# A change to a kernel

A Trainium2 kernel in raw Bass. Each change is traced through the code before it is run; then its result is given, and at the end why.

## The inputs

From the reference program:

~~~python
kernel_name = 'mk_adaln_d1_jaxref_r8_327db2'
_drawn_inputs = setup_inputs
def setup_inputs(seed: int=0):
    np.random.seed(seed)
    _w = jnp.asarray
    def _L0_attn_setup():
        import jax, jax.numpy as jnp
        import numpy as np
        N_HEADS = 16
        PALACE_PERIOD = 8
        def _palace_mask(T, inter_palace_weight):
            idx = jnp.arange(T) % PALACE_PERIOD
            intra = idx[:, None] == idx[None, :]
            w = jax.nn.sigmoid(inter_palace_weight)
            return jnp.where(intra, jnp.float32(1.0), w)
        key = jax.random.key(seed)
        B, T, D = (2, 256, 128)
        x = jax.random.normal(key, (B, T, D), dtype=jnp.float32)
        inter_palace_weight = jnp.array(0.1, dtype=jnp.float32)
        return {'x': x, 'inter_palace_weight': inter_palace_weight}
    _L0_attn_in = _L0_attn_setup()
    def _L0_ffn_setup():
        import jax, jax.numpy as jnp
        import numpy as np
        B, L, D = (2, 256, 128)
        E = 15
        H = D * 1
        K = 3
        T = 1.0
        key = jax.random.key(seed)
        ks = jax.random.split(key, 12)
        s = 0.02
        return {'x': jax.random.normal(ks[0], (B, L, D), dtype=jnp.float32), 'router_W': jax.random.normal(ks[1], (D, E), dtype=jnp.float32) * s, 'router_b': jnp.zeros((E,), dtype=jnp.float32), 'sW1': jax.random.normal(ks[2], (D, H), dtype=jnp.float32) * s, 'sb1': jnp.zeros((H,), dtype=jnp.float32), 'sW2': jax.random.normal(ks[3], (H, D), dtype=jnp.float32) * s, 'sb2': jnp.zeros((D,), dtype=jnp.float32), 'eW1': jax.random.normal(ks[4], (E, D, H), dtype=jnp.float32) * s, 'eb1': jnp.zeros((E, H), dtype=jnp.float32), 'eW2': jax.random.normal(ks[5], (E, H, D), dtype=jnp.float32) * s, 'eb2': jnp.zeros((E, D), dtype=jnp.float32)}
    _L0_ffn_in = _L0_ffn_setup()
    _L0_c = _w((lambda *s: np.random.randn(*s).astype(np.float32) * 0.05)(2, 128))
    _L0_wmod = _w((lambda *s: np.random.randn(*s).astype(np.float32) * 0.05)(128, 6 * 128) * 128 ** (-0.5))
    _d = {'L0_attn_x': _L0_attn_in['x'], 'L0_attn_inter_palace_weight': _L0_attn_in['inter_palace_weight'], 'L0_ffn_router_W': _L0_ffn_in['router_W'], 'L0_ffn_router_b': _L0_ffn_in['router_b'], 'L0_ffn_sW1': _L0_ffn_in['sW1'], 'L0_ffn_sb1': _L0_ffn_in['sb1'], 'L0_ffn_sW2': _L0_ffn_in['sW2'], 'L0_ffn_sb2': _L0_ffn_in['sb2'], 'L0_ffn_eW1': _L0_ffn_in['eW1'], 'L0_ffn_eb1': _L0_ffn_in['eb1'], 'L0_ffn_eW2': _L0_ffn_in['eW2'], 'L0_ffn_eb2': _L0_ffn_in['eb2'], 'L0_c': _L0_c, 'L0_wmod': _L0_wmod}
    _x0 = _d['L0_attn_x']
    _d['L0_attn_x'] = jax.random.normal(jax.random.fold_in(jax.random.key(seed), 1), (2, 1024, 128), dtype=_x0.dtype)
    del _x0
    return _d
def setup_inputs(seed=0):
    import zlib
    import numpy as np
    out = dict(_drawn_inputs(seed))
    spreads = {'L0_ffn_router_b': (0.0, 0.8),
     'L0_ffn_sb1': (0.0, 0.8),
     'L0_ffn_sb2': (0.0, 0.287),
     'L0_ffn_eb1': (0.0, 0.8),
     'L0_ffn_eb2': (0.0, 0.8)}
    factors = {'L0_ffn_router_W': 8.0,
     'L0_ffn_sW1': 7.359,
     'L0_ffn_sW2': 5.814,
     'L0_ffn_eW1': 8.0,
     'L0_ffn_eW2': 8.0}
    for name, (base, spread) in spreads.items():
        noise = np.random.default_rng([zlib.crc32(name.encode()), seed]).standard_normal(out[name].shape)
        drawn = base * np.exp(spread * noise) if base else spread * noise
        out[name] = jnp.asarray(drawn.astype(out[name].dtype))
    for name, factor in factors.items():
        out[name] = (out[name] * factor).astype(out[name].dtype)
    return out
~~~

## The kernel

This version passes the check below. Parts that the changes do not touch are left out, as marked.

~~~python
from contextlib import ExitStack
import concourse.bass as bass
from concourse import mybir
F32 = mybir.dt.float32
BF16 = mybir.dt.bfloat16
I32 = mybir.dt.int32
U32 = mybir.dt.uint32
ALU = mybir.AluOpType
ACT = mybir.ActivationFunctionType
AX = mybir.AxisListType
RMAX = bass.bass_isa.ReduceOp.max
B, T, D = 2, 1024, 128
H, HD = 16, 8
C = 8
M = T // C
E, K = 15, 3
NT = B * T
TILES = B * C
HG = B * H
G = 4
EPS = 1e-5
SCALE = HD ** -0.5
SAFE_EXPONENT = 60.0
ROUNDING = 1.001
PARTS = 3
ROWS = PARTS * PARTS * HD
KROWS = ROWS + PARTS
NG = HG // G
KEY_LOADS, QUERY_LOADS, SHIFT_LOADS = PARTS, 1, 2
STEPS = 2 * C
ITERS = HG // G // 2
SEC = G * C + 1
# ... lines 33 to 35 left out
SLOTS = 3
CH = 512
HALVES = T // CH
FCH = T // CH
# ... lines 40 to 42 left out
def adaln_block(nc, x, ipw, router_w, router_b, sw1, sb1, sw2, sb2, ew1, eb1, ew2, eb2, cvec, wmod, out,
                force_exact=False):
    ctx = ExitStack()
    with ctx:
        def sb(name, shape, dt=F32):
            return ctx.enter_context(nc.sbuf_tensor(name, shape, dt))
        def ps(name, shape):
            return ctx.enter_context(nc.psum_tensor(name, shape, F32))
        def sem(name):
            return ctx.enter_context(nc.semaphore(name))
        x_sb = sb("x_sb", [128, C, B * D])
        h_sb = sb("h_sb", [128, C, B * D])
        attn = sb("attn", [128, C, B * D])
        hT = sb("hT", [128, NT])
        hw = sb("hw", [128, T])
        rem = sb("rem", [128, 2, T])
        part = sb("part", [128, B, PARTS, 2, T], BF16)
        keys = [sb(f"keys{j}", [KROWS, G, T], BF16) for j in range(2)]
        qry = [sb(f"qry{j}", [KROWS, G, 2, T], BF16) for j in range(2)]
        val = [sb(f"val{j}", [128, C, G, 32]) for j in range(2)]
        prob = [sb(f"prob{j}", [128, G, T]) for j in range(2)]
        oT = sb("oT", [128, T])
        rden = sb("rden", [128, C, G])
# ... lines 66 to 69 left out
        sil = sb("sil", [128, 4, B])
        silb = sb("silb", [128, B, 128])
        wm = sb("wm", [128, 6 * D])
        mod = sb("mod", [128, 5, B * D])
        modt = sb("modt", [128, B * D])
        gbT = sb("gbT", [128, 4, B])
        modT = sb("modT", [128, 3, B])
# ... lines 77 to 83 stand in the diff
        reach = sb("reach", [128, 8])
        flag = sb("flag", [128, 1], I32)
        shift = sb("shift", [128, HG, C])
        srem = sb("srem", [128, B * 128])
        spart1 = sb("spart1", [128, PARTS], BF16)
        spart = sb("spart", [128, PARTS, B * 128], BF16)
        rw = sb("rw", [128, E])
# ... lines 91 to 103 left out
        ws2 = sb("ws2", [128, D])
        bs1 = sb("bs1", [128, 1])
        free = part[:].rearrange("p b a s t -> p (b a s t)").bitcast(F32)
        cwb = [free[:, k * T:(k + 1) * T] for k in range(3)]
        cwr = [free[0:1, (3 + k) * T:(4 + k) * T] for k in range(3)]
        cwT = rem[0:E]
        hid = prob[0][:].rearrange("p q (a t) -> p (q a) t", t=CH)
# ... lines 111 to 116 stand in the diff
        shift_d = nc.dram_tensor("shift_d", (PARTS, HG, T), BF16, kind="Internal").ap()
        cw_d = nc.dram_tensor("cw_d", (B, E, T), F32, kind="Internal").ap()
        ld_c = sem("ld_c")
        ld_wm = sem("ld_wm")
        ld_x = [sem("ld_x0"), sem("ld_x1")]
        ld_ffn = sem("ld_ffn")
        consts = sem("consts")
# ... lines 124 to 131 left out
        reach_ok = sem("reach_ok")
        z_ok = sem("z_ok")
        h_ok = sem("h_ok")
        hmod_ok = sem("hmod_ok")
        hT_mm = sem("hT_mm")
        hT_ok = sem("hT_ok")
        hw_ok = sem("hw_ok")
# ... lines 139 to 145 stand in the diff
        ex_max = sem("ex_max")
        ex_seq = sem("ex_seq")
        shiftT_mm = sem("shiftT_mm")
        spart_ok = sem("spart_ok")
# ... lines 150 to 155 stand in the diff
        pv_done = sem("pv_done")
        evac = sem("evac")
        norm_done = sem("norm_done")
        h2T_mm = sem("h2T_mm")
        h2T_ok = sem("h2T_ok")
        logit_mm = sem("logit_mm")
# ... lines 162 to 179 left out
        dve_seq = sem("dve_seq")
        pool_seq = sem("pool_seq")
        block = ctx.enter_context(nc.Block())
        def uses(last=False, first=False):
            extra = {H2T_AT: "h2T", LOGIT_AT: "logit", CWT_AT: "cwT"} if last else {}
            told = []
            for j in range(2):
                section = [("score", j, u // G, u % G) for u in range(G * C)]
                section.insert(OUT_AT, ("none" if first and j == 0 else "turn", j, 0, 0))
                told += section
            for at in sorted(extra):
                told.insert(at, (extra[at], 0, 0, 0))
            return told
        FIRST, MIDDLE, LAST = uses(first=True), uses(), uses(last=True)
        def fill_count(it, r, body):
            return BODY * it - (0 if body is FIRST else 1) + sum(u[0] != "none" for u in body[:r + 1])
        def exp_count(it, units):
            return G * STEPS * it + units
        def pv_count(it, step, half):
            return HALVES * STEPS * it - HALVES + HALVES * step + half + 1
        def evac_count(it, j, half):
            return 2 * HALVES * it - HALVES + HALVES * j + half + 1
        def norm_count(it, j):
            return 2 * it + j
        def chunk(b, m, q):
            return FALL * b + FCH * m + q
        def exact_wanted(eng):
# ... lines 207 to 224 stand in the diff
            return row.rearrange("p (n d q) -> p n d q", q=G, d=HD)
        def over_classes(row):
            return row.unsqueeze(1).broadcast_to((128, C, D))
        def cols(b):
            return slice(b * D, (b + 1) * D)
        def experts(eng, b, lo, hi, work):
            if hi - lo > 1:
                with eng.Fori(lo, hi) as i:
                    for k in range(3):
                        work(i, k)
            else:
                for k in range(3):
                    work(lo, k)
        @block.sync
        def _(sp):
            with nc.allow_non_contiguous_dma(reason="small transposed vectors"):
                sp.dma_start(cT[:], cvec.rearrange("b d -> d b")).then_inc(ld_c, 16)
                sp.dma_start(x_sb[:, :, cols(0)], x[0].rearrange("(m c) d -> m c d", c=C)).then_inc(ld_x[0], 16)
                sp.dma_start(wcol[:, 0:1], ipw.partition_broadcast(128)).then_inc(ld_c, 16)
                sp.dma_start(wm[:], wmod).then_inc(ld_wm, 16)
                sp.dma_start(x_sb[:, :, cols(1)], x[1].rearrange("(m c) d -> m c d", c=C)).then_inc(ld_x[1], 16)
                sp.dma_start(rw[:], router_w).then_inc(ld_ffn, 16)
                sp.dma_start(rb[:], router_b.partition_broadcast(128)).then_inc(ld_ffn, 16)
                sp.dma_start(b2c[:, 0:1], sb2.rearrange("(h o) -> h o", o=1)).then_inc(ld_ffn, 16)
                sp.dma_start(b2r[:], eb2).then_inc(ld_ffn, 16)
# ... lines 250 to 264 stand in the diff
                             src[:, :, 2 * T * lo:2 * T * hi].broadcast_to((PARTS, PARTS * HD, (hi - lo) * 2 * T))
                             ).then_inc(signal, 16)
            def load_shift(n, j, signal):
                for s in range(2):
                    sp.dma_start(qry[j][ROWS:KROWS, :, s], shift_d[:, bass.ds(G * n, G)]).then_inc(signal, 16)
            def load_group(it, j):
                n = 2 * it + j
                load_shift(n, j, opnd[j])
# ... lines 273 to 285 stand in the diff
                    load_queries(qry[0], n, ex_ld)
# ... lines 287 to 308 stand in the diff
                    load_group(it, j)
            def load_row(b, e, k):
                sp.dma_start(cwr[k], cw_d[b, bass.ds(e, 1), :]).then_inc(row_ld[k], 16)
            def load_weights(e, k):
                sp.dma_start(w1[k][:], ew1[e]).then_inc(w_ld[k], 16)
                sp.dma_start(w2[k][:], ew2[e]).then_inc(w_ld[k], 16)
# ... lines 315 to 334 left out
            for b in range(B):
                sp.wait_ge(y_ok, b + 1)
                sp.dma_start(out_v[b], h_sb[:, :, cols(b)]).then_inc(out_wr, 16)
            sp.wait_ge(out_wr, 16 * B)
        @block.gpsimd
        def _(pool):
            pool.sem_inc(gat_ok, RING)
# ... lines 342 to 351 left out
            for j in range(2):
                last = nc.gpsimd.memset(val[j][:, :, :, HD:HD + 1], 1.0)
            last.then_inc(consts, 1)
            for j in range(2):
                last = nc.gpsimd.memset(keys[j][:], 1.0)
            last.then_inc(consts, 1)
            def copy_values(it, j):
                at = 2 * G * HD * it + G * HD * j
                nc.gpsimd.tensor_copy(val[j][:, :, :, 0:HD],
                                      h_sb[:, :, bass.ds(at, G * HD)].rearrange("m c (d q) -> m c q d", q=G)
                                      ).then_inc(val_ok[j], 1)
# ... lines 363 to 383 stand in the diff
                    pool.wait_ge(pv_done, pv_count(it, -C if j == 0 else 0, HALVES - 1))
                    copy_values(it, j)
            def spread(b, i, k):
                pool.wait_ge(row_ld[k], 16 * (E // 3 * b + i + 1))
                pool.wait_ge(pool_seq, 3 + E * b + 3 * i + k)
                nc.gpsimd.tensor_tensor(spare[:], ones[0:1, 0:1], ones[0:1, 0:1], ALU.mult).then_inc(pool_seq, 1)
# ... lines 390 to 393 left out
            def weight(i, k):
                spread(0, i, k)
                for q in range(FCH):
# ... lines 397 to 400 left out
                    nc.gpsimd.tensor_tensor(gat[:, 2 * k + q], hid[:, 2 * k + q], cwb[k][:, q * CH:(q + 1) * CH],
# ... lines 402 to 408 left out
        def _(act):
            act.sem_inc(hid_ok, UPB)
# ... lines 411 to 420 left out
            nc.scalar.activation(modT[:].rearrange("p k b -> p (k b)"), slot[2][:, CH:CH + 3 * B],
                                 ACT.Copy).then_inc(mod_ok, 1)
            nc.scalar.activation(mod[:, 0:2], acc[:, 0:CH], ACT.Copy).then_inc(mod_ok, 1)
            act.wait_ge(mod_mm, 2)
            nc.scalar.activation(mod[:, 2:4], acc[:, CH:T], ACT.Copy).then_inc(mod_ok, 1)
            nc.scalar.activation(mod[:, 4], slot[2][:, 0:B * D], ACT.Copy).then_inc(mod_ok, 1)
            act.wait_ge(aff_ok, 1)
            for b in range(B):
                if b:
                    act.wait_ge(rem_ok, HALVES)
# ... lines 431 to 440 stand in the diff
                        nc.scalar.activation(part[:, b, 0, 1, at], hw[:, at], ACT.Copy).then_inc(cut_a, 1)
                        act.wait_ge(rem_ok, half + 1)
                        nc.scalar.activation(part[:, b, 1, 1, at], rem[:, 1, at], ACT.Copy).then_inc(cut_a, 1)
                if b == 0:
# ... lines 445 to 450 stand in the diff
                act.wait_ge(lsub, b + 1)
                nc.scalar.activation(lg[:, b, 1], lg[:, b, 0], ACT.Exp).then_inc(lexp, 1)
            def weights_to_sbuf(b, src):
                nc.scalar.activation(cwT[:, b], src[0:E, :], ACT.Copy).then_inc(cwT_ok, 1)
            def exps(it, body):
                for r, (kind, j, c, q) in enumerate(body):
                    if kind in ("none", "turn", "logit"):
                        continue
                    act.wait_ge(filled, fill_count(it, r, body))
                    if kind == "h2T":
                        h2_to_sbuf(0, slot[r % SLOTS])
                    elif kind == "cwT":
                        weights_to_sbuf(0, slot[r % SLOTS])
                    else:
                        step = C * j + c
                        if q == 0 and not (body is FIRST and step < 2):
                            act.wait_ge(pv_done, pv_count(it, step - 1, HALVES - 1))
                        nc.scalar.activation(prob[c % 2][:, q, :], slot[r % SLOTS][:], ACT.Exp,
                                             scale=SCALE).then_inc(exp_done, 1)
                    if body is LAST and r == LOGIT_AT + 4:
                        exp_logits(0)
            exps(0, FIRST)
# ... lines 473 to 475 left out
            def hidden(b, m, at, bias, after=None):
                for q in range(FCH):
# ... lines 478 to 480 left out
                    nc.scalar.activation(hid[:, at + q], up_bank[(at + q) % UPB], ACT.Relu,
                                         bias=bias).then_inc(hid_ok, 1)
            def gated(b):
                act.wait_ge(ffn_mm, b + 1)
                for q in range(FCH):
                    nc.scalar.activation(hT[:, b * T + q * CH:b * T + (q + 1) * CH], acc[:, q * CH:(q + 1) * CH],
                                         ACT.Identity, bias=gbT[:, 3, b:b + 1], scale=gbT[:, 2, b:b + 1]
# ... lines 488 to 493 left out
            h2_to_sbuf(1, slot[2])
# ... lines 495 to 500 left out
            weights_to_sbuf(1, slot[2])
# ... lines 502 to 507 left out
        def _(dve):
            seq = [0]
            v = nc.vector
            def link(ins):
                seq[0] += 1
                ins.then_inc(dve_seq, 1)
                dve.wait_ge(dve_seq, seq[0])
            dve.wait_ge(act_exp, 2)
# ... lines 516 to 527 stand in the diff
                link(v.tensor_scalar(rint[:, b, 0], var.bitcast(I32), 1, None, ALU.logical_shift_right))
                link(v.tensor_scalar(rint[:, b, 1], rint[:, b, 0], -1.0, float(0x5F3759DF), ALU.mult, ALU.add))
                link(v.tensor_copy(y, rint[:, b, 1].bitcast(F32)))
                for _ in range(3):
                    link(v.tensor_tensor(t, y, y, ALU.mult))
                    link(v.scalar_tensor_tensor(t, t, -0.5, var, ALU.mult, ALU.mult))
                    link(v.scalar_tensor_tensor(y, t, 1.5, y, ALU.add, ALU.mult))
            def normalised(src, b, reorder=False, lo=0, hi=C):
                for c in range(lo, hi):
                    z_c, x_c = h_sb[:, c, cols(b)], src[:, c, cols(b)]
                    if reorder:
                        z_c, x_c = grouped(z_c), in_groups(x_c)
                    last = v.tensor_scalar(z_c, x_c, mv[:, b, c, 0:1],
                                           rstd[:, b, 1, c:c + 1], ALU.subtract, ALU.mult)
                return last
            def modulated(b, add_row, mul_row):
                h_b = h_sb[:, :, cols(b)]
                link(v.tensor_tensor(h_b, h_b, over_classes(mod[:, mul_row, cols(b)]), ALU.mult))
                return v.tensor_tensor(h_b, h_b, over_classes(mod[:, add_row, cols(b)]), ALU.add)
            def gate(dst, tmp):
                link(v.tensor_scalar(tmp, dst, -1.0, 0.25, ALU.mult, ALU.max))
                link(v.tensor_tensor(tmp, tmp, dst, ALU.max))
                link(v.tensor_scalar(dst, dst, 0.0, 2.0, ALU.is_ge, ALU.mult))
                link(v.scalar_tensor_tensor(dst, dst, -1.0, tmp, ALU.add, ALU.mult))
            def cut(b):
                for half in range(HALVES):
                    at = slice(half * CH, (half + 1) * CH)
                    src = hT[:, b * T + half * CH:b * T + (half + 1) * CH]
                    n = HALVES * b + half
                    dve.wait_ge(hT_ok, n + 1)
                    v.tensor_copy(part[:, b, 0, 0, at], src).then_inc(cut_v, 1)
# ... lines 559 to 582 stand in the diff
            link(v.reciprocal(wcol[:, 2:3], wcol[:, 1:2]))
            v.tensor_scalar(aff[:, 1], aff[:, 0], wcol[:, 2:3], None, ALU.mult)
            v.tensor_scalar(aff[:, 2], modT[:, 0], wcol[:, 2:3], None, ALU.mult).then_inc(aff_ok, 1)
            normalised(x_sb, 0, True, 0, C // 2).then_inc(z_ok, 1)
# ... lines 587 to 592 stand in the diff
            link(v.tensor_scalar(reach[:, 2:3], reach[:, 1:2], float(HD) ** 0.5, None, ALU.mult))
            link(v.scalar_tensor_tensor(reach[:, 3:4], reach[:, 0:1], float(D) ** 0.5, reach[:, 2:3], ALU.mult, ALU.add))
            link(v.scalar_tensor_tensor(reach[:, 4:5], reach[:, 3:4], -ROUNDING, reach[:, 3:4], ALU.mult, ALU.mult))
            limit = 1.0 if force_exact else -SAFE_EXPONENT / SCALE
            v.tensor_scalar(flag[:], reach[:, 4:5], limit, None, ALU.is_lt).then_inc(flag_ok, 1)
            link(v.tensor_copy(spart1[:, 0:1], reach[:, 4:5]))
# ... lines 599 to 606 stand in the diff
            exact = exact_wanted(dve)
            with dve.If(exact > 0):
                dve.sem_inc(ex_max, C)
                with dve.Fori(0, NG) as n:
                    for u in range(G * C):
                        dve.wait_ge(ex_mm, G * C * n + u + 1)
                        v.reduce_max(shift[:].rearrange("p g c -> p (g c)")[:, bass.ds(G * C * n + u, 1)],
                                     slot[u % 2][:], AX.X, negate=True).then_inc(ex_max, 1)
                dve.wait_ge(shiftT_mm, 1)
                dve.wait_ge(shift_wr, 16)
                sT = acc[:, 0:B * 128]
                v.tensor_copy(spart[:, 0], sT).then_inc(ex_seq, 1)
                dve.wait_ge(ex_seq, 1)
                v.tensor_tensor(srem[:], sT, spart[:, 0], ALU.subtract).then_inc(ex_seq, 1)
                dve.wait_ge(ex_seq, 2)
                v.tensor_copy(spart[:, 1], srem[:]).then_inc(ex_seq, 1)
                dve.wait_ge(ex_seq, 3)
                v.tensor_tensor(spart[:, 2], srem[:], spart[:, 1], ALU.subtract).then_inc(spart_ok, 1)
# ... lines 625 to 632 left out
            def take_sums(it, j):
                for half in range(HALVES):
                    dve.wait_ge(pv_done, pv_count(it, C * j, half))
                    v.tensor_copy(oT[:, half * CH:(half + 1) * CH],
                                  acc[:, half * CH:(half + 1) * CH]).then_inc(evac, 1)
            def divide(it, j, count, src):
                dve.wait_ge(filled, count)
                sums = src[:].rearrange("m (c q k) -> m c q k", c=C, q=G)
                link(v.reciprocal(rden[:], sums[:, :, :, HD]))
                at = G * HD * (2 * it + j - 1)
                v.tensor_tensor(attn[:, :, at:at + G * HD].rearrange("m c (q d) -> m c q d", q=G),
                                sums[:, :, :, 0:HD], rden[:].unsqueeze(3).broadcast_to((128, C, G, HD)),
                                ALU.mult).then_inc(norm_done, 1)
            def residual(b):
                a = attn[:, :, cols(b)]
                link(v.tensor_tensor(a, a, over_classes(mod[:, 2, cols(b)]), ALU.mult))
                link(v.tensor_tensor(a, a, x_sb[:, :, cols(b)], ALU.add))
            def route(b, src):
                def over_tiles(row):
                    return row.unsqueeze(1).broadcast_to((128, C, E))
                def over_experts(col):
                    return col.unsqueeze(2).broadcast_to((128, C, E))
                l0, l1, l2, l3 = (lg[:, b, k] for k in range(4))
                link(v.tensor_tensor(l0, src[:, 0:16 * C].rearrange("p (t e) -> p t e", e=16)[:, :, 0:E],
                                     over_tiles(rb[:]), ALU.add))
                link(v.reduce_max(lred[:, b, 0], l0, AX.X))
                v.tensor_tensor(l0, l0, over_experts(lred[:, b, 0]), ALU.subtract).then_inc(lsub, 1)
# ... lines 660 to 663 left out
                for c in range(C):
                    last = v.max(top[:, b, c], l0[:, c])
                link(last)
                for c in range(C):
                    last = v.max_index(topi[:, b, c], top[:, b, c], l0[:, c])
                link(last)
# ... lines 670 to 675 left out
            for it in range(ITERS):
                body = FIRST if it == 0 else LAST if it == ITERS - 1 else MIDDLE
                for j in range(2):
                    if it + j == 0:
                        continue
                    take_sums(it, j)
                    r = body.index(("turn", j, 0, 0))
                    divide(it, j, fill_count(it, r, body), slot[r % SLOTS])
# ... lines 684 to 690 stand in the diff
                        r = body.index(("logit", 0, 0, 0))
                        dve.wait_ge(filled, fill_count(it, r, body))
                        route(0, slot[r % SLOTS])
            take_sums(ITERS, 0)
# ... lines 695 to 701 stand in the diff
            route(1, slot[2])
            for q in range(FCH):
                dve.wait_ge(hid_ok, UPB + chunk(1, 0, q) + 1)
                dve.wait_ge(l2_done, RING + FALL)
                v.tensor_copy(gat[:, q + 4], hid[:, q + 4]).then_inc(gat_ok, 1)
            def weight(i, k):
                dve.wait_ge(cwb_ok, E + 3 * i + k + 1)
                for q in range(FCH):
# ... lines 710 to 712 left out
                    v.tensor_tensor(gat[:, 2 * k + q], hid[:, 2 * k + q], cwb[k][:, q * CH:(q + 1) * CH],
                                    ALU.mult).then_inc(gat_ok, 1)
            experts(dve, 1, 0, E // 3, weight)
            for b in range(B):
                dve.wait_ge(y_mm, b + 1)
                v.tensor_tensor(h_sb[:, :, cols(b)], attn[:, :, cols(b)],
                                slot[b][:].rearrange("m (c d) -> m c d", c=C), ALU.add).then_inc(y_ok, 1)
        @block.tensor
        def _(pe):
            mm = nc.tensor.matmul
            def turn(dst, src, lo=0, hi=C):
                for c in range(lo, hi):
                    last = nc.tensor.transpose(dst[:, c * M:(c + 1) * M], src(c), ident[:])
                return last
            pe.sem_inc(l2_done, RING)
            pe.wait_ge(wmp_ok, 1)
            pe.wait_ge(silu_ok, 1)
            for k, w_k in enumerate((wmp[:, 0:D], wmp[:, D:2 * D], wm[:, 5 * D:6 * D])):
                mm(slot[2][:, CH + k * B:CH + (k + 1) * B], w_k, sil[:, 3], start=True, stop=True)
            def spread_modulation(dst, w, n):
                for b in range(B):
                    last = mm(dst.rearrange("p (k b d) -> p k b d", k=n, b=B)[:, :, b], silb[:, b], w,
                              start=True, stop=True)
                return last
            pe.wait_ge(silb_ok, B)
            spread_modulation(acc[:, 0:CH], wmp[:], 2).then_inc(mod_mm, 1)
            spread_modulation(acc[:, CH:T], wm[:, 2 * D:4 * D], 2)
            spread_modulation(slot[2][:, 0:B * D], wm[:, 4 * D:5 * D], 1).then_inc(mod_mm, 1)
            pe.wait_ge(consts, 2)
# ... lines 742 to 748 stand in the diff
                for half in range(HALVES):
                    lo, hi = half * CH, (half + 1) * CH
                    cuts = [(lo, hi, 1)]
                    if lo <= c * M < hi:
                        cuts = [(lo, c * M, 1), (c * M, (c + 1) * M, 0), ((c + 1) * M, hi, 1)]
                    for a, z, s in cuts:
                        if z > a:
                            last = mm(dst[:, a:z], k_c, qry[j][0:rows, q, s, a:z], start=True, stop=True)
                return last
            exact = exact_wanted(pe)
            with pe.If(exact > 0):
                pe.wait_ge(hw_ok, HALVES * B)
                with pe.Fori(0, NG) as n:
                    pe.wait_ge(ex_ld, 16 * (KEY_LOADS + QUERY_LOADS) * (n + 1))
                    for u in range(G * C):
                        pe.wait_ge(ex_max, G * C * n + u + C - 1)
                        scores(slot[u % 2], 0, u // C, u % C, ROWS).then_inc(ex_mm, 1)
                pe.wait_ge(ex_max, C * HG + C)
                pe.wait_ge(mod_ok, 4)
                for b in range(B):
                    last = nc.tensor.transpose(acc[:, b * 128:(b + 1) * 128],
                                               shift[:, b * H:(b + 1) * H].rearrange("p h c -> p (h c)"), ident[:])
                last.then_inc(shiftT_mm, 1)
                pe.wait_ge(spart_ok, 2)
            def weigh(jv, cp, half):
                for q in range(G):
                    last = mm(acc[32 * q:32 * q + 32, half * CH:(half + 1) * CH], val[jv][:, cp, q, :],
                              prob[cp % 2][:, q, half * CH:(half + 1) * CH], start=cp == 0, stop=cp == C - 1,
                              tile_position=(0, 32 * q))
                last.then_inc(pv_done, 1)
            def logits(b, dst):
                for c in range(C):
                    last = mm(dst[:, 16 * c:16 * c + E], hT[:, b * T + c * M:b * T + (c + 1) * M], rw[:],
                              start=True, stop=True)
                return last
            def turn_weights(b, dst):
                return turn(dst[0:E], lambda c: lg[:, b, 3, c])
            def free_slot(it, r, body):
                p = r - SLOTS
# ... lines 788 to 793 stand in the diff
                kind, j = body[p][0:2]
                if kind == "turn":
                    pe.wait_ge(norm_done, norm_count(it, j))
                elif kind == "h2T":
                    pe.wait_ge(h2T_ok, 1)
                elif kind == "logit":
                    pe.wait_ge(lsub, 1)
                elif kind == "cwT":
                    pe.wait_ge(cwT_ok, 1)
                else:
                    pe.wait_ge(exp_done, exp_count(it, sum(u[0] == "score" for u in body[:p + 1])))
            def attend(it, body):
                for r, (kind, j, c, q) in enumerate(body):
                    if kind == "none":
                        continue
                    dst = slot[r % SLOTS]
                    free_slot(it, r, body)
                    if kind == "turn":
                        pe.wait_ge(evac, evac_count(it, j, HALVES - 1))
                        turn(dst, lambda c: oT[:, c * M:(c + 1) * M]).then_inc(filled, 1)
                    elif kind == "h2T":
                        pe.wait_ge(h_ok, 1)
                        turn(dst, lambda c: h_sb[:, c, cols(0)]).then_inc(filled, 1)
                    elif kind == "logit":
                        pe.wait_ge(h2T_ok, 1)
                        pe.wait_ge(ld_ffn, 112)
                        logits(0, dst).then_inc(filled, 1)
                    elif kind == "cwT":
                        pe.wait_ge(cw_ok, 1)
                        turn_weights(0, dst).then_inc(filled, 1)
                    if kind != "score":
                        continue
                    if c == 0 and q == 0:
                        pe.wait_ge(opnd[j], 16 * (OPND_LOADS * (it + 1) - (QUERY_LOADS if j == 0 else 0)))
                        if body is FIRST and j == 0:
                            pe.wait_ge(first_q, 16 * 2)
                    scores(dst, j, q, c, KROWS).then_inc(filled, 1)
                    step = C * j + c
                    if q % 2 == 1 and not (body is FIRST and step == 0):
                        half, cp, jp = q // 2, (c - 1) % C, j if c else 1 - j
                        if half == 0:
                            pe.wait_ge(exp_done, exp_count(it, G * step))
                            if cp == 0:
                                pe.wait_ge(val_ok[jp], it + 1)
                        if cp == 0 and not (body is FIRST and j == 0):
# ... lines 839 to 845 stand in the diff
            attend(ITERS - 1, LAST)
            pe.wait_ge(exp_done, exp_count(ITERS, 0))
            for half in range(HALVES):
                weigh(1, C - 1, half)
            def up(b, m, at, w, fresh=False):
                for q in range(FCH):
                    n = chunk(b, m, q)
                    pe.wait_ge(hid_ok, UPB + n - q if fresh else n + 1)
                    mm(up_bank[(at + q) % UPB], w[:], hT[:, b * T + q * CH:b * T + (q + 1) * CH],
                       start=True, stop=True).then_inc(l1_done, 1)
            def down(b, m, at, w, start=False):
                for q in range(FCH):
                    pe.wait_ge(gat_ok, RING + chunk(b, m, q) + 1)
                    mm(acc[:, q * CH:(q + 1) * CH], w[:], gat[:, at + q], start=start, stop=False).then_inc(l2_done, 1)
            def loaded(b, i, k):
                pe.wait_ge(w_ld[k], 48 * (E // 3 * b + i + 1))
            def routed(b, i, k, last=False):
                if not last:
# ... lines 864 to 867 left out
            def close(b):
                for q in range(FCH):
                    last = mm(acc[:, q * CH:(q + 1) * CH], b2r[:], cwT[:, b, q * CH:(q + 1) * CH], start=False, stop=True)
                last.then_inc(ffn_mm, 1)
# ... lines 872 to 874 left out
            pe.wait_ge(evac, evac_count(ITERS, 0, HALVES - 1))
            turn(slot[2], lambda c: oT[:, c * M:(c + 1) * M]).then_inc(filled, 1)
# ... lines 877 to 881 left out
            turn(slot[2], lambda c: h_sb[:, c, cols(1)]).then_inc(h2T_mm, 1)
            experts(pe, 0, 2, 3, lambda i, k: routed(0, i, k))
            pe.wait_ge(h2T_ok, 2)
            logits(1, slot[2]).then_inc(logit_mm, 1)
            experts(pe, 0, 3, 4, lambda i, k: routed(0, i, k))
            pe.wait_ge(cw_ok, 2)
            turn_weights(1, slot[2]).then_inc(cwT_mm, 1)
            experts(pe, 0, 4, 5, lambda i, k: routed(0, i, k, last=k == 2))
# ... lines 890 to 896 left out
            experts(pe, 1, E // 3 - 1, E // 3, lambda i, k: routed(1, i, k, last=k == 2))
# ... lines 898 to 900 left out
            for b in range(B):
                pe.wait_ge(ffT_ok, FCH * (b + 1))
                turn(slot[b], lambda c: hT[:, b * T + c * M:b * T + (c + 1) * M]).then_inc(y_mm, 1)
# ... lines 904 to 906 left out
def kernel(**inputs):
# ... lines 908 to 918 left out
    out = nc.dram_tensor("out", (B, T, D), F32, kind="ExternalOutput").ap()
# ... lines 920 to 922 left out
~~~

## The check

Each version is built for the chip and then run in the instruction-level simulator with its race detector on. The run must end, and the outputs must be finite and agree with the reference within bounds. A version can fail by a data race, a semaphore race, a deadlock, NaN or inf, wrong values, a read of memory that it has not written, or a refusal by the build. The simulator fills memory that was never written with NaN and refuses most reads of bytes that still belong to an earlier tile.

## Change 1, to the kernel above

~~~diff
--- before.py
+++ after.py
@@ -77,7 +77,7 @@
         aff = sb("aff", [128, 3, B])
         wmp = sb("wmp", [128, 2 * D])
         wcol = sb("wcol", [128, 3])
-        stats = sb("stats", [128, C, 6])
+        stats = sb("stats", [128, B, C, 6])
         mv = sb("mv", [128, B, C, 2])
         rstd = sb("rstd", [128, B, 3, C])
         rint = sb("rint", [128, B, 2, C], I32)
@@ -111,6 +111,7 @@
         gat = prob[1][:].rearrange("p q (a t) -> p (q a) t", t=CH)
         slot = [ps(f"slot{k}", [128, T]) for k in range(SLOTS)]
         acc = ps("acc", [128, T])
+        z_slot = [slot[0], slot[2]]
         up_bank = [slot[0][:, 0:CH], slot[0][:, CH:T], slot[1][:, 0:CH]]
         key_d = nc.dram_tensor("key_d", (NG, PARTS, HD, G, T), BF16, kind="Internal").ap()
         qry_d = nc.dram_tensor("qry_d", (NG, PARTS, HD, G, 2, T), BF16, kind="Internal").ap()
@@ -139,7 +140,9 @@
         rem_ok = sem("rem_ok")
         cut_a = sem("cut_a")
         cut_v = sem("cut_v")
-        part_wr = [sem(f"part_wr{k}") for k in range(3)]
+        cut_p = sem("cut_p")
+        first_wr = [sem(f"first_wr{k}") for k in range(PARTS)]
+        part_wr = [sem("part_wr0"), sem("part_wr1")]
         flag_ok = sem("flag_ok")
         ex_ld = sem("ex_ld")
         ex_mm = sem("ex_mm")
@@ -150,6 +153,7 @@
         shift_wr = sem("shift_wr")
         opnd = [sem("opnd0"), sem("opnd1")]
         first_q = sem("first_q")
+        rest_go = sem("rest_go")
         val_ok = [sem("val_ok0"), sem("val_ok1")]
         filled = sem("filled")
         exp_done = sem("exp_done")
@@ -207,18 +211,24 @@
             eng.wait_ge(flag_ok, 1)
             return eng.value_load(flag[0:1, 0:1], min_val=0, max_val=1)
         OPND_LOADS = KEY_LOADS + QUERY_LOADS + SHIFT_LOADS
-        PART_WRITES = [2 * PARTS, 2 * PARTS, 2 * PARTS]
+        PART_WRITES = 2 * PARTS
         def write_part(eng, b, p, lo, hi, signal):
+            n = HALVES * b + HALVES - 1
             if b == 0:
-                eng.wait_ge(cut_v, (5, 6, 8)[p])
+                eng.wait_ge(cut_v, 3 * n + p + 1)
                 eng.wait_ge(cut_a, (3, 4, 4)[p])
             else:
-                eng.wait_ge(cut_v, 8 + (6, 7, 8)[p])
+                eng.wait_ge(cut_v, 3 * n + (2, 3, 3)[p])
+            if p == PARTS - 1:
+                eng.wait_ge(cut_p, n + 1)
             src = part[32 * lo:32 * hi, b, p]
             lo, hi = NG // B * b + lo, NG // B * b + hi
             eng.dma_start(key_d[lo:hi, p].rearrange("n d q t -> n (d q) t"), src[:, 0]).then_inc(signal, 16)
             eng.dma_start(qry_d[lo:hi, p].rearrange("n d q s t -> n (d q) (s t)"),
                           src.rearrange("f s t -> f (s t)")).then_inc(signal, 16)
+        def write_shift(eng):
+            eng.dma_start(shift_d.rearrange("p (b h) (c m) -> p b (h c) m", b=B, c=C).rearrange("p b q m -> q p b m"),
+                          spart[:].rearrange("q p (b m) -> q p b m", b=B)).then_inc(shift_wr, 16)
         def in_groups(row):
             return row.rearrange("p (n q d) -> p n d q", q=G, d=HD)
         def grouped(row):
@@ -250,15 +260,14 @@
                 sp.dma_start(ws1[:], sw1).then_inc(ld_ffn, 16)
                 sp.dma_start(ws2[:], sw2).then_inc(ld_ffn, 16)
                 sp.dma_start(bs1[:], sb1.rearrange("(h o) -> h o", o=1)).then_inc(ld_ffn, 16)
-            def write_shift():
-                sp.dma_start(shift_d.rearrange("p (b h) (c m) -> p b (h c) m", b=B, c=C).rearrange("p b q m -> q p b m"),
-                             spart[:].rearrange("q p (b m) -> q p b m", b=B)).then_inc(shift_wr, 16)
+            def load_key_part(dst, n, a, signal):
+                at = HD * PARTS * a
+                src = key_d[bass.ds(n, 1), a].rearrange("n d q t -> n d (q t)")
+                sp.dma_start(dst[at:at + PARTS * HD].rearrange("k q t -> k (q t)"),
+                             src.broadcast_to((PARTS, HD, G * T))).then_inc(signal, 16)
             def load_keys(dst, n, signal):
                 for a in range(PARTS):
-                    at = HD * PARTS * a
-                    src = key_d[bass.ds(n, 1), a].rearrange("n d q t -> n d (q t)")
-                    sp.dma_start(dst[at:at + PARTS * HD].rearrange("k q t -> k (q t)"),
-                                 src.broadcast_to((PARTS, HD, G * T))).then_inc(signal, 16)
+                    load_key_part(dst, n, a, signal)
             def load_queries(dst, n, signal, lo=0, hi=G):
                 src = qry_d[bass.ds(n, 1)].rearrange("n p d q s t -> n (p d) (q s t)")
                 sp.dma_start(dst[0:ROWS, lo:hi].rearrange("k q s t -> k (q s t)"),
@@ -273,13 +282,16 @@
                 load_keys(keys[j], n, opnd[j])
                 load_queries(qry[j], n, opnd[j])
             for p in range(PARTS):
-                write_part(sp, 0, p, 0, 1, part_wr[0])
-            sp.wait_ge(spart_ok, 1)
-            write_shift()
+                write_part(sp, 0, p, 0, 1, first_wr[p])
+            def wait_first_parts(n):
+                for p in range(n):
+                    sp.wait_ge(first_wr[p], 32)
             exact = exact_wanted(sp)
             with sp.If(exact > 0):
-                for wr, n in zip(part_wr, PART_WRITES):
-                    sp.wait_ge(wr, 16 * n)
+                sp.sem_inc(rest_go, 1)
+                wait_first_parts(PARTS)
+                for b in range(B):
+                    sp.wait_ge(part_wr[b], 16 * PART_WRITES)
                 with sp.Fori(0, NG) as n:
                     sp.wait_ge(ex_max, G * C * n + C)
                     load_keys(keys[0], n, ex_ld)
@@ -287,22 +299,24 @@
                 sp.wait_ge(ex_max, C * HG + C)
                 sp.wait_ge(shift_wr, 16)
                 sp.wait_ge(spart_ok, 2)
-                write_shift()
+                write_shift(sp)
                 sp.wait_ge(shift_wr, 32)
             sp.wait_ge(consts, 5)
-            sp.wait_ge(part_wr[0], 16 * PART_WRITES[0])
-            load_keys(keys[0], 0, opnd[0])
+            for p in range(PARTS):
+                sp.wait_ge(first_wr[p], 32)
+                load_key_part(keys[0], 0, p, opnd[0])
             load_queries(qry[0], 0, first_q, 0, G // 2)
             sp.wait_ge(shift_wr, 16)
             load_shift(0, 0, opnd[0])
             load_queries(qry[0], 0, first_q, G // 2, G)
-            sp.wait_ge(part_wr[1], 16 * PART_WRITES[1])
+            sp.sem_inc(rest_go, 1)
+            sp.wait_ge(part_wr[0], 16 * PART_WRITES)
             load_group(0, 1)
             for k in range(3):
                 sp.dma_start(w1[k][:], ew1[k]).then_inc(w_ld[k], 16)
                 sp.dma_start(w2[k][:], ew2[k]).then_inc(w_ld[k], 16)
                 sp.dma_start(b1[k][:], eb1[k].rearrange("(h o) -> h o", o=1)).then_inc(w_ld[k], 16)
-            sp.wait_ge(part_wr[2], 16 * PART_WRITES[2])
+            sp.wait_ge(part_wr[1], 16 * PART_WRITES)
             with sp.Fori(1, ITERS) as it:
                 for j in range(2):
                     sp.wait_ge(filled, BODY * it + SEC * (j + 1) - 1 - BODY)
@@ -363,21 +377,30 @@
             def modulate(b):
                 pool.wait_ge(hT_mm, HALVES * (b + 1))
                 h_b = h_sb[:, :, cols(b)]
+                if b == 0:
+                    third_part(0)
                 nc.gpsimd.tensor_tensor(h_b, h_b, over_classes(mod[:, 1, cols(b)]), ALU.mult).then_inc(hmod_ok, 1)
+                if b == 0:
+                    third_part(1)
                 pool.wait_ge(hmod_ok, 2 * b + 1)
                 nc.gpsimd.tensor_tensor(h_b, h_b, over_classes(mod[:, 0, cols(b)]), ALU.add).then_inc(hmod_ok, 1)
+            def third_part(half):
+                at = slice(half * CH, (half + 1) * CH)
+                pool.wait_ge(cut_a, 2 * half + 2)
+                nc.gpsimd.tensor_tensor(part[:, 0, 2, 1, at], rem[:, 1, at], part[:, 0, 1, 1, at],
+                                        ALU.subtract).then_inc(cut_p, 1)
             pool.wait_ge(ca1_ok, 1)
             modulate(0)
             pool.wait_ge(consts, 5)
             pool.wait_ge(hmod_ok, 2)
             for j in range(2):
                 copy_values(0, j)
-            pool.wait_ge(first_q, 16 * (QUERY_LOADS + 1))
+            pool.wait_ge(rest_go, 1)
             for p in range(PARTS):
-                write_part(pool, 0, p, 1, NG // B, part_wr[1])
+                write_part(pool, 0, p, 1, NG // B, part_wr[0])
             modulate(1)
             for p in range(PARTS):
-                write_part(pool, 1, p, 0, NG // B, part_wr[2])
+                write_part(pool, 1, p, 0, NG // B, part_wr[1])
             pool.wait_ge(hmod_ok, 4)
             with pool.Fori(1, ITERS) as it:
                 for j in range(2):
@@ -431,10 +454,10 @@
                 for half in range(HALVES):
                     act.wait_ge(hT_mm, HALVES * b + half + 1)
                     at = slice(half * CH, (half + 1) * CH)
-                    nc.scalar.activation(hT[:, b * T + half * CH:b * T + (half + 1) * CH], slot[b][:, at],
+                    nc.scalar.activation(hT[:, b * T + half * CH:b * T + (half + 1) * CH], z_slot[b][:, at],
                                          ACT.Identity, bias=modT[:, 0, b:b + 1], scale=aff[:, 0, b:b + 1]
                                          ).then_inc(hT_ok, 1)
-                    nc.scalar.activation(hw[:, at], slot[b][:, at], ACT.Identity, bias=aff[:, 2, b:b + 1],
+                    nc.scalar.activation(hw[:, at], z_slot[b][:, at], ACT.Identity, bias=aff[:, 2, b:b + 1],
                                          scale=aff[:, 1, b:b + 1]).then_inc(hw_ok, 1)
                     if b == 0:
                         act.wait_ge(hw_ok, half + 1)
@@ -445,6 +468,8 @@
                     act.wait_ge(reach_ok, 1)
                     nc.scalar.activation(spart[:], spart1[:].unsqueeze(2).broadcast_to((128, PARTS, B * 128)),
                                          ACT.Copy).then_inc(spart_ok, 1)
+                    act.wait_ge(spart_ok, 1)
+                    write_shift(act)
             def h2_to_sbuf(b, src):
                 nc.scalar.activation(hT[:, b * T:(b + 1) * T], src[:], ACT.Copy).then_inc(h2T_ok, 1)
             def exp_logits(b):
@@ -516,12 +541,13 @@
             link(v.tensor_scalar(sil[:, 1], sil[:, 0], 1.0, None, ALU.add))
             link(v.reciprocal(sil[:, 2], sil[:, 1]))
             v.tensor_tensor(sil[:, 3], sil[:, 2], cT[:], ALU.mult).then_inc(silu_ok, 1)
-            def statistics(src, b):
+            def moments(src, b, lo=0, hi=C):
+                for c in range(lo, hi):
+                    last = v.bn_stats(stats[:, b, c], src[:, c, cols(b)])
+                return last
+            def statistics(b):
                 for c in range(C):
-                    last = v.bn_stats(stats[:, c], src[:, c, cols(b)])
-                link(last)
-                for c in range(C):
-                    last = v.bn_aggr(mv[:, b, c], stats[:, c])
+                    last = v.bn_aggr(mv[:, b, c], stats[:, b, c])
                 link(last)
                 var, y, t = rstd[:, b, 0], rstd[:, b, 1], rstd[:, b, 2]
                 link(v.tensor_scalar(var, mv[:, b, :, 1], EPS, None, ALU.add))
@@ -559,24 +585,26 @@
                     dve.wait_ge(hw_ok, n + 1)
                     if b:
                         link(v.tensor_copy(part[:, b, 0, 1, at], hw[:, at]))
-                    else:
+                    elif half == 0:
+                        link(moments(x_sb, 1, C // 2, C))
+                    if b == 0:
                         dve.wait_ge(cut_a, 2 * n + 1)
                     v.tensor_tensor(rem[:, 1, at], hw[:, at], part[:, b, 0, 1, at], ALU.subtract).then_inc(rem_ok, 1)
-                    dve.wait_ge(cut_v, 4 * n + 1)
+                    dve.wait_ge(cut_v, 3 * n + 1)
                     link(v.tensor_tensor(rem[:, 0, at], src, part[:, b, 0, 0, at], ALU.subtract))
                     v.tensor_copy(part[:, b, 1, 0, at], rem[:, 0, at]).then_inc(cut_v, 1)
                     if b:
                         dve.wait_ge(rem_ok, n + 1)
                         link(v.tensor_copy(part[:, b, 1, 1, at], rem[:, 1, at]))
-                    dve.wait_ge(cut_v, 4 * n + 2)
+                    dve.wait_ge(cut_v, 3 * n + 2)
                     v.tensor_tensor(part[:, b, 2, 0, at], rem[:, 0, at], part[:, b, 1, 0, at],
                                     ALU.subtract).then_inc(cut_v, 1)
-                    if b == 0:
-                        dve.wait_ge(cut_a, 2 * n + 2)
-                    v.tensor_tensor(part[:, b, 2, 1, at], rem[:, 1, at], part[:, b, 1, 1, at],
-                                    ALU.subtract).then_inc(cut_v, 1)
+                    if b:
+                        v.tensor_tensor(part[:, b, 2, 1, at], rem[:, 1, at], part[:, b, 1, 1, at],
+                                        ALU.subtract).then_inc(cut_p, 1)
             dve.wait_ge(ld_x[0], 16)
-            statistics(x_sb, 0)
+            link(moments(x_sb, 0))
+            statistics(0)
             link(v.tensor_scalar(wcol[:, 1:2], wcol[:, 1:2], 1.0, None, ALU.add))
             dve.wait_ge(mod_ok, 1)
             link(v.tensor_scalar(aff[:, 0], modT[:, 1], 1.0, None, ALU.add))
@@ -587,6 +615,8 @@
             normalised(x_sb, 0, True, C // 2, C).then_inc(z_ok, 1)
             dve.wait_ge(mod_ok, 2)
             v.tensor_scalar(mod[:, 1], mod[:, 1], 1.0, None, ALU.add).then_inc(ca1_ok, 1)
+            dve.wait_ge(ld_x[1], 16)
+            moments(x_sb, 1, 0, C // 2)
             cut(0)
             v.tensor_reduce(reach[:, 1:2], mod[:, 0], AX.X, ALU.max, apply_absolute_value=True)
             link(v.tensor_reduce(reach[:, 0:1], mod[:, 1], AX.X, ALU.max, apply_absolute_value=True))
@@ -599,8 +629,7 @@
             link(v.tensor_tensor(reach[:, 5:6], reach[:, 4:5], spart1[:, 0:1], ALU.subtract))
             link(v.tensor_copy(spart1[:, 1:2], reach[:, 5:6]))
             v.tensor_tensor(spart1[:, 2:3], reach[:, 5:6], spart1[:, 1:2], ALU.subtract).then_inc(reach_ok, 1)
-            dve.wait_ge(ld_x[1], 16)
-            statistics(x_sb, 1)
+            statistics(1)
             normalised(x_sb, 1, True, 0, C // 2).then_inc(z_ok, 1)
             normalised(x_sb, 1, True, C // 2, C).then_inc(z_ok, 1)
             cut(1)
@@ -684,7 +713,8 @@
                     if (it, j) == (ITERS // 2, 0):
                         dve.wait_ge(norm_done, norm_count(it, j))
                         residual(0)
-                        statistics(attn, 0)
+                        link(moments(attn, 0))
+                        statistics(0)
                         link(normalised(attn, 0))
                         modulated(0, 3, 4).then_inc(h_ok, 1)
                     if (it, j) == (ITERS - 1, 0):
@@ -695,7 +725,8 @@
             divide(ITERS, 0, fill_count(ITERS - 1, len(LAST), LAST) + 1, slot[2])
             dve.wait_ge(norm_done, norm_count(ITERS, 0))
             residual(1)
-            statistics(attn, 1)
+            link(moments(attn, 1))
+            statistics(1)
             link(normalised(attn, 1))
             modulated(1, 3, 4).then_inc(h_ok, 1)
             dve.wait_ge(logit_mm, 1)
@@ -742,7 +773,7 @@
             for b in range(B):
                 for half in range(HALVES):
                     pe.wait_ge(z_ok, HALVES * b + half + 1)
-                    turn(slot[b], lambda c: h_sb[:, c, cols(b)], half * C // HALVES,
+                    turn(z_slot[b], lambda c: h_sb[:, c, cols(b)], half * C // HALVES,
                          (half + 1) * C // HALVES).then_inc(hT_mm, 1)
             def scores(dst, j, q, c, rows):
                 k_c = keys[j][0:rows, q, c * M:(c + 1) * M]
@@ -788,6 +819,8 @@
                 while p >= 0 and body[p][0] == "none":
                     p -= SLOTS
                 if p < 0:
+                    if body is FIRST and r == 2:
+                        pe.wait_ge(hw_ok, HALVES * B)
                     if body is not FIRST:
                         pe.wait_ge(exp_done, exp_count(it, p + 1))
                     return
@@ -839,7 +872,7 @@
                             pe.wait_ge(evac, evac_count(it, j, half))
                         weigh(jp, cp, half)
             pe.wait_ge(mod_ok, 4)
-            pe.wait_ge(hw_ok, HALVES * B)
+            pe.wait_ge(hw_ok, HALVES)
             attend(0, FIRST)
             with pe.Fori(1, ITERS - 1) as it:
                 attend(it, MIDDLE)
~~~

### Trace

1. Hunks in order.
 - `stats` gains a B axis; 24 to 48 floats per row, +192 bytes.
 - `z_slot = [slot[0], slot[2]]` (PSUM).
 - `cut_p`, `first_wr[3]`, two `part_wr`, and `rest_go` are declared.
 - `write_part` has new `cut_v`, `cut_a` and `cut_p` counts; `write_shift` becomes shared.
 - SP: `load_key_part`, `first_wr` waits, `rest_go` increments, `part_wr` renumbered.
 - Pool: `third_part(half)` reads `rem[:, 1]` and `part[:, 0, 1, 1]`, writes `part[:, 0, 2, 1]`, and increments `cut_p`; it waits on `rest_go` before its writes.
 - ACT reads `z_slot[b]` and issues the first shift write.
 - DVE: `moments` is split from `statistics`; `cut` makes three `cut_v` increments per half; the last cut for b = 0 moves to Pool.
 - PE: transposes go to `z_slot[b]`; FIRST waits `hw_ok` 2, and 4 at r == 2.

2. Do the `cut_v` counts fit? A half gives three increments: part 0, part 1, part 2 of plane 0. For b = 0, n = 1, the waits are 4, 5, 6, the second half's three pieces. For b = 1, n = 3, they are 11, 12, 12. Plane 1 of part 0 is written through `link` before 11, and plane 1 of part 1 through `link` before 12. Plane 1 of part 2 is under `cut_p` >= n + 1: 2 and 4. ACT's plane 1 pieces for b = 0 are `cut_a` 3 and 4. The counts fit.

3. Are the DMA counts right? Each `first_wr[p]` receives two DMAs, 32, and is waited at 32. `part_wr[0]` and `part_wr[1]` receive 3 × 2 × 16 = 96, waited at 16 * 6 = 96. Each key part load waits for its own part; the queries come after all three waits. Good.

4. Can `rest_go` hang Pool? SP increments it without any Pool wait: in the exact branch before the `part_wr` waits, otherwise after the first loads and before `part_wr[0]`. Before that, SP needs `first_wr`, hence `cut_p` 2, which `third_part(0)` and `(1)` give inside `modulate(0)`, ahead of the `rest_go` wait. Their `cut_a` waits are 2 and 4, given by ACT from DVE's `rem_ok` 1 and 2. DVE waits for nothing of Pool's there. No cycle.

5. Does the shift write have its data and order? ACT waits `spart_ok` 1 after the activation, then issues the DMA. In the exact branch DVE waits `shift_wr` 16 before overwriting `spart`, and SP waits 16 before its own write. Closed.

6. Is slot[2] free for the b = 1 transposes? ACT's reads of the modulation in slot[2] precede its b = 0 activations, and the Trainium skill's PSUM page gives ScalarE a strict FIFO. The b = 1 `z_ok` comes from DVE after `cut(0)`, which waited for `hT_ok` 2 and `hw_ok` 2. PE waits for `z_ok` 3. In FIRST, slot[0] is protected by `hw_ok` 2, slot[1] no longer holds z, and a score at r == 2 waits `hw_ok` 4. `OUT_AT` is left out, so the position of "none" stays unseen. Nothing fails on the printed lines.

7. Are the statistics filled? `moments(x_sb, 1, 0, C // 2)` fills classes 0..3 after `ld_x[1]`; at half 0 of `cut(0)` classes 4..7 follow and are linked. The first four are earlier on the same DVE queue, with many linked instructions between. `statistics(1)` reads 0..7, all written. The attention uses fill eight and link.

8. Is Pool's new operand legal? `third_part` is a tensor_tensor with SBUF operands in fp32 and bf16, no PSUM. It writes `part[:, 0, 2, 1]`, which nobody else now writes, and `cut_p` covers it.

9. Who may overwrite what Pool reads? `rem = sb("rem", [128, 2, T])` has no b axis. Pool reads `rem[:, 1, 0:512]` in `third_part(0)` and `rem[:, 1, 512:1024]` in `third_part(1)`. DVE writes the same bytes in `cut(1)`: `v.tensor_tensor(rem[:, 1, at], hw[:, at], part[:, b, 0, 1, at], ALU.subtract).then_inc(rem_ok, 1)`. In the old text DVE did both the read and the next write. Question: does any wait put the Pool read before the DVE write?

10. The waits before the b = 1, half 0 write are `hT_ok` 3, `hw_ok` 3 and linked `dve_seq` counts. `hT_ok` 3 and `hw_ok` 3 come from ACT, which waited for `rem_ok` 2 and `hT_mm` 3. `rem_ok` is from DVE, `hT_mm` 3 from PE after `z_ok` 3, and `z_ok` 3 from DVE after `statistics(1)`. `cut(0)` itself for b = 0 waits on `cut_a` 1 and 3, from ACT. The lines between `cut(0)` and `cut(1)` wait for nothing of Pool's. `cut_p`, `hmod_ok` and `val_ok` are Pool's signals after these reads; DVE, and the ACT and PE steps leading to this write, wait on none of them. `consts` lies before the reads. `exact_wanted(dve)` comes after `cut(1)`.

11. Timing does not supply an edge. On a usual run Pool's two subtracts finish well ahead, but Pool also does a 1024-element multiply between them, and could be late. The pair Pool read, DVE write of `rem[:, 1]` is unordered on every schedule, for both halves. If late, Pool would cut part 3 of batch 0 from batch 1's remainder.

12. Does `cut_p` suffer too? SP's `write_part(0, 2)` waits for 2. Pool supplies two, DVE supplies two more in `cut(1)`, and nothing orders Pool's two before DVE's. The wait for 2 can thus be met by DVE's increments: a semaphore race of the same missing edge. Within DVE's `cut(1)`, the `rem[:, 1]` write for half 0 comes before the first DVE increment of `cut_p`, so the memory conflict is met earlier.

13. Forecast: step 9's missing edge is certain on every schedule, and the overwrite of `rem[:, 1]` should be reported ahead of the mixed increments on `cut_p`. Values would probably be right on the ordinary schedule; space, build and deadlock show no fault. The expected failure is a data race on `rem`, with the semaphore race as the rival reading.

Verdict before the run: it fails with a data race (chance of passing: 6 in 100).

### Result

The version failed with a data race.

~~~text
RaceCondition: Single-core race (core 0)
WRITE(rem) without proper synchronization with prior op READ(rem) which is Pool instruction #16, but this WRITE is only synchronized with Pool instructions through #8.
Prior Instruction I-469 :  PL TensorTensor wait:S[cut_a]>=2 out=[dt.bfloat16@part_set+5120:[[12288, 128], [1, 512]]] in=[dt.float32@rem_set+1024:[[2048, 128], [1, 512]], dt.bfloat16@part_set+3072:[[12288, 128], [1, 512]]] op=AluOpType.subtract  update:S[cut_p]++1
Current Instruction I-1674 : DVE TensorTensor wait:S[dve_seq]>=45 out=[dt.float32@rem_set+1024:[[2048, 128], [1, 512]]] in=[dt.float32@hw_set:[[1024, 128], [1, 512]], dt.bfloat16@part_set+7168:[[12288, 128], [1, 512]]] op=AluOpType.subtract  update:S[rem_ok]++1
~~~

## Trying a fix

Steps 9 and 10 found it: I-469 is `third_part(0)`, the Pool read of `rem[:, 1]` at byte 1024 of `rem_set` under `cut_a` 2; I-1674 is the DVE half 0 overwrite in `cut(1)`. DVE is synchronized with Pool only through #8, not #16. Step 12's mixed `cut_p` increments need the same edge.

~~~diff
--- before.py
+++ after.py
@@ -590,4 +590,6 @@
                     if b == 0:
                         dve.wait_ge(cut_a, 2 * n + 1)
+                    else:
+                        dve.wait_ge(cut_p, HALVES)
                     v.tensor_tensor(rem[:, 1, at], hw[:, at], part[:, b, 0, 1, at], ALU.subtract).then_inc(rem_ok, 1)
                     dve.wait_ge(cut_v, 3 * n + 1)
~~~

Before batch 1's first remainder write, DVE now waits for both Pool subtracts. That orders both halves of `rem[:, 1]` and puts DVE's `cut_p` increments 3 and 4 after the two that SP counts. Waiting for 1 at half 0 would leave the counts mixed. Pool needs only signals issued before `cut(1)`, so no cycle appears. No space is added. The remaining risk is a hidden fault in the `slot[2]` move, where `OUT_AT` is unseen. Chance of passing: 86 in 100.

The patched version passed the check.

The pass bears out that the missing edge was the fault, and the added wait cures it; the patched version was not run on a chip. One count of 2 also mends `cut_p`, at the price that DVE's half 0 write can no longer overlap `third_part(1)`. In the first try, "at byte 1024 of `rem_set`" is false: the offset counts float32 elements, so it is byte 4096. "Pool needs only signals issued before `cut(1)`" holds for the two subtracts, but not for `write_part(pool, 1, ...)`, which waits for `cut_v` 11 and 12.

## Why change 1 failed

The deciding rule is in the Trainium skill's overview page: engines run in parallel and synchronise only through semaphores. Before the change DVE did both the last read of `rem[:, 1]` and the next write, and the `dve_seq` waits of its linked instructions between the two kept them in order.

On a chip. The edge was missing there as well. A late Pool would build batch 0's third part from batch 1's remainder. How often that would happen is not run.

The trace in hindsight. The forecast was right, by the real cause. Steps 9 and 10 decided it.

Step 1 is false in "24 to 48 floats": `[C, 6]` is 8 × 6 = 48 floats, and with B it is 96; the +192 bytes stands. It is also false that `write_part` has new `cut_a` counts: `(3, 4, 4)[p]` is an unchanged line.

Step 4 is false in "SP increments it without any Pool wait": `write_part(sp, 0, 2, ...)` first waits for `cut_p` 2, meant to be Pool's two increments, as the same step later says. Its "Before that, SP needs `first_wr`" is also false for the exact branch, where `sp.sem_inc(rest_go, 1)` stands ahead of `wait_first_parts(PARTS)`; of those two waits only the one for `cut_p` comes earlier there. Its conclusion of no cycle holds.

Step 6 left the place of "none" open, since `OUT_AT` is not printed.

Step 10 places `hmod_ok` after both reads, but its first increment, on the multiply, comes between `third_part(0)` and `third_part(1)`. Nothing on the way to the DVE write waits for it, so the conclusion holds.

The result settles the `rem` doubt and the ranking over step 12. The mixed increments on `cut_p` were real by the code, though not reported. In the patched version DVE's two increments come after the two that SP counts, so they are safe on the same semaphore.

To carry over. When one step of a chain moves to another engine, find the next overwrite of every scratch buffer it reads and check that a wait, direct or through other engines, puts it after the new reader's read. If two engines then increment one semaphore, check that each threshold can be met only by the intended increments.
